# A change to a kernel

A Trainium2 kernel in Tile for eight cores. Each change is traced through the code before it is run; then its result is given, and at the end why.

## The inputs

From the reference program:

~~~python
kernel_name = 'mk_sandwich_d1_jaxref_r8_26acef'
~~~

The reference program's inputs, by name, type and shape, before any split over the cores:

~~~text
L0_attn_x: bfloat16 [4, 1024, 128]
L0_attn_Wq: bfloat16 [128, 128]
L0_attn_bq: bfloat16 [128]
L0_attn_Wk: bfloat16 [128, 128]
L0_attn_bk: bfloat16 [128]
L0_attn_Wv: bfloat16 [128, 128]
L0_attn_bv: bfloat16 [128]
L0_attn_Wo: bfloat16 [128, 128]
L0_attn_bo: bfloat16 [128]
L0_attn_rel_key: bfloat16 [256, 8]
L0_ffn_w1_w: bfloat16 [512, 128]
L0_ffn_w1_s: bfloat16 [512]
L0_ffn_w2_w: bfloat16 [512, 128]
L0_ffn_w2_s: bfloat16 [512]
L0_ffn_h1_w: bfloat16 [512, 512]
L0_ffn_h1_s: bfloat16 [512]
L0_ffn_h2_w: bfloat16 [512, 512]
L0_ffn_h2_s: bfloat16 [512]
L0_ffn_w3_w: bfloat16 [128, 512]
L0_ffn_w3_s: bfloat16 [128]
~~~

## The kernel

This version passes the check below.

~~~python
import contextlib
import re
import numpy as np
import ml_dtypes
import concourse.bass as bass
import concourse.tile as tile
from concourse import mybir
from concourse.kernels.custom_comms.mesh import tile_mesh_allgather_device
FP32 = mybir.dt.float32
I32 = mybir.dt.int32
BF16 = mybir.dt.bfloat16
ACT = mybir.ActivationFunctionType
ALU = mybir.AluOpType
SCALE = 8 ** -0.5
EPS = 1e-5
TW = 512
T0 = 128
MAGIC = 0x5F3759DF
C_ID = 0
C_EDGE = 128
C_HM = C_EDGE + 28
C_DM = C_HM + 8
C_CM = C_DM + 16
C_PM = C_CM + 128
C_RR = C_PM + 2
C_W = C_RR + 1024
ONCE = re.compile(r"(tab0|st\d|rs\d|no\d|fl\d|fc\d|pj\d|pv\d|qc\d|kc\d|vc\d|qh\d|qrc?\d|bqf|kb|hm5|EL|A|rel|T|cm|wom|bwc?|sw\d|wt\d|wc\d)(?![a-zA-Z])")
NEG = -1e30
SAFE_LO, SAFE_HI = 1e-20, 1e20
def input_shard_spec():
    return {"L0_attn_x": (("core_a", "core_b"), None, None)}
def _consts():
    p = np.arange(128)
    q, d = p // 64, p % 8
    ident = p[:, None] == p[None, :]
    c = np.arange(128)[None, :]
    rr = np.concatenate([(q[:, None] == c // 64) & (7 - i == (c % 64) // 8) & (c % 8 == d[:, None]) for i in range(8)], axis=1)
    p16, i2 = (p // 8)[:, None], (p % 8)[:, None]
    cc = np.arange(14)[None, :]
    lo = p16 == np.maximum(cc - 14 + 2 * i2, 0)
    hi = p16 == 2 + cc + 2 * i2
    hm = ((p // 8) % 8)[:, None] == np.arange(8)[None, :]
    dm = d[:, None] == (np.arange(16) % 8)[None, :]
    a = np.arange(128)[None, :]
    cm = p[:, None] <= 2 * (a % 64) + a // 64
    pm = ((p // 8) % 2)[:, None] == np.arange(2)[None, :]
    parts = [ident, lo, hi, hm, dm, cm, pm, rr]
    return np.concatenate([np.asarray(t, np.float32) for t in parts], axis=1).astype(ml_dtypes.bfloat16)
class Plan:
    HOP = 70
    SAME = {"DVE": 125, "ACT": 130, "POOL": 60, "PE": 0}
    def __init__(self, buffers):
        self.tasks, self.pool = {}, {k: list(v) for k, v in buffers.items()}
    def add(self, name, engines, ns, emit, after=(), due=0.0, take=None, free=(), at=0):
        assert name not in self.tasks, name
        self.tasks[name] = dict(
            engines=engines if isinstance(engines, tuple) else (engines,), ns=ns, emit=emit, after=tuple(after),
            due=due, take=take, free=tuple(free), at=at, order=len(self.tasks),
        )
    def run(self, fillers=None):
        todo, end, clock = dict(self.tasks), {}, {}
        self.end = end
        held, back = {}, {k: [(0, b) for b in v] for k, v in self.pool.items()}
        eng_of, order = {}, []
        engines = sorted({e for t in todo.values() for e in t["engines"]})
        clock = {e: 0 for e in engines}
        for t in todo.values():
            for a in t["after"]:
                assert a in self.tasks, a
        while todo:
            best = None
            for name, t in todo.items():
                if any(a not in end for a in t["after"]):
                    continue
                slot = None
                if t["take"]:
                    if not back[t["take"]]:
                        continue
                    slot = min(back[t["take"]])
                for e in t["engines"]:
                    ready = max([t["at"]] + [end[a] + (self.HOP if eng_of[a] != e else self.SAME[e]) for a in t["after"]])
                    if slot:
                        ready = max(ready, slot[0] + self.HOP)
                    start = max(ready, clock[e])
                    key = (start, t["due"], t["order"])
                    if best is None or key < best[0]:
                        best = (key, name, e, slot)
            assert best, sorted(todo)
            (start, _, _), name, e, slot = best
            t = todo.pop(name)
            if fillers and e == "PE" and fillers(clock[e], start):
                order.append((clock[e], len(order), "fill", None, (start - clock[e])))
            end[name], eng_of[name] = start + t["ns"], e
            clock[e] = end[name]
            if slot:
                back[t["take"]].remove(slot)
                held[t["take"], name] = slot[1]
            for kind, owner in t["free"]:
                back[kind].append((end[name], held[kind, owner]))
            order.append((start, len(order), name, e, held.get((t["take"], name))))
        self.end = end
        return order
def kernel(tc, ins, outs):
    nc = tc.nc
    x = ins["L0_attn_x"]
    rel = ins["L0_attn_rel_key"]
    out = outs[0]
    cst = nc.inline_tensor(_consts(), name="cst")
    with contextlib.ExitStack() as st:
        cp = st.enter_context(tc.tile_pool(name="cp", bufs=1))
        wk = st.enter_context(tc.tile_pool(name="wk", bufs=3))
        pp_ = st.enter_context(tc.tile_pool(name="pp_", bufs=6))
        lgp = st.enter_context(tc.tile_pool(name="lgp", bufs=1, space=bass.MemoryType.PSUM))
        msp = st.enter_context(tc.tile_pool(name="msp", bufs=1, space=bass.MemoryType.PSUM))
        avp = st.enter_context(tc.tile_pool(name="avp", bufs=1, space=bass.MemoryType.PSUM))
        tiles = {}
        def ct(shape, dt, name):
            if name not in tiles:
                tiles[name] = cp.tile(shape, dt, name=name)
            return tiles[name]
        lgs = [lgp.tile([128, 2, 512], FP32, name="lg%d" % i) for i in range(2)]
        b1s = [msp.tile([128, 512], FP32, name="b1_%d" % i) for i in range(3)]
        avb = avp.tile([128, 2, 8, 17], FP32, name="avb")
        def wide(i, dt, shape):
            v = b1s[i][:]
            if dt == BF16:
                v = v.bitcast(BF16)
            v = v[0:shape[0], 0:int(np.prod(shape[1:]))]
            return v.rearrange("p (a b) -> p a b", a=shape[1]) if len(shape) == 3 else v
        E = mybir.EngineType
        st.enter_context(tc.manual_schedule(engines={E.PE, E.Activation, E.DVE, E.SP, E.Pool}))
        V, S, G_, PE = nc.vector, nc.scalar, nc.gpsimd, nc.tensor
        Aw = ct([128, 2, 128], BF16, "Aw")
        zero = ct([128, 512], BF16, "zero")
        V.memset(zero[:], 0.0)
        T = ct([128, TW], BF16, "T")
        V.memset(T[:], 0.0)
        Vx = ct([128, 8, 8, 17], BF16, "Vx")
        V.memset(Vx[:, :, :, 16:17], 1.0)
        ones1 = ct([1, 128], BF16, "ones1")
        V.memset(ones1[:], 1.0)
        epsb = ct([128, 1], FP32, "epsb")
        V.memset(epsb[:], EPS)
        V.memset(Aw[:, 1, :], 0.0)
        rv = V.partition_id() % 2
        xt = ct([128, 8, 128], BF16, "xt")
        xv = x[0].rearrange("(n p) e -> p n e", p=128)
        C = ct([128, C_RR], BF16, "C")
        RR = ct([128, 8, 128], BF16, "RR")
        A = ct([128, 2, 2, 64], BF16, "A")
        W = {nm: ct([128, 128], BF16, nm) for nm in ("Wk", "Wq", "Wv", "Wo")}
        def ldw(nm):
            nc.sync.dma_start(out=W[nm][:], in_=ins["L0_attn_" + nm][:, :])
        nc.sync.dma_start(out=xt[:, 0:2, :], in_=xv[:, 0:2, :])
        nc.sync.dma_start(out=C[:], in_=cst[:, 0:C_RR])
        ldw("Wq")
        nc.sync.dma_start(out=xt[:, 2:4, :], in_=xv[:, 2:4, :])
        ldw("Wk")
        nc.sync.dma_start(out=RR[:].rearrange("p i c -> p (i c)"), in_=cst[:, C_RR:C_W])
        nc.sync.dma_start(out=Aw[:, 0, 0:120], in_=bass.AP(tensor=rel, offset=0, ap=[[8, 128], [1, 120]]))
        nc.sync.dma_start(out=Aw[0:114, 1, 0:120], in_=bass.AP(tensor=rel, offset=1024, ap=[[8, 114], [1, 120]]))
        ldw("Wv")
        nc.sync.dma_start(out=xt[:, 4:8, :], in_=xv[:, 4:8, :])
        ldw("Wo")
        cols = ct([128, 8], BF16, "cols")
        def col(i, src):
            G_.dma_start(out=cols[:, i:i + 1], in_=src)
            return cols[:, i:i + 1]
        def vec(nm):
            return ins[nm][:].rearrange("(p o) -> p o", o=1)
        bqc = col(0, vec("L0_attn_bq"))
        bkc = col(1, vec("L0_attn_bk"))
        r0c = col(2, bass.AP(tensor=rel, offset=0, ap=[[0, 16], [1, 8], [1, 1]]))
        Eg = ct([128, 2, 8], BF16, "Eg")
        for i in range(2):
            G_.dma_start(out=Eg[:, i, :], in_=bass.AP(tensor=rel, offset=1920 * i, ap=[[8, 16], [0, 8], [1, 8]]))
        hm5 = ct([128, 8, 64], BF16, "hm5")
        ident = C[:, C_ID:C_ID + 128]
        hmask = C[:, C_HM:C_HM + 8]
        dmask = C[:, C_DM:C_DM + 16]
        G_.tensor_copy(hm5[:], hmask.unsqueeze(2).to_broadcast([128, 8, 64]))
        bvc = col(3, vec("L0_attn_bv"))
        s3c = col(4, vec("L0_ffn_w3_s"))
        bor = ct([1, 2, 128], BF16, "bor")
        G_.dma_start(out=bor[:, 0, :], in_=ins["L0_attn_bo"][:].rearrange("(o e) -> o e", o=1))
        wn, sc = {}, {}
        for nm, wd in (("w1", 128), ("w2", 128), ("h1", 512), ("h2", 512)):
            wn[nm] = ct([128, 4, wd], BF16, nm + "n")
            nc.sync.dma_start(out=wn[nm][:], in_=ins["L0_ffn_" + nm + "_w"][:, :].rearrange("(p a) i -> p a i", a=4))
            sc[nm] = ct([128, 4], BF16, nm + "s")
            G_.dma_start(out=sc[nm][:], in_=ins["L0_ffn_" + nm + "_s"][:].rearrange("(p a) -> p a", a=4))
        w3n = ct([128, 512], BF16, "w3n")
        nc.sync.dma_start(out=w3n[:], in_=ins["L0_ffn_w3_w"][:, :])
        rg = G_.partition_id() % 2
        xo = ct([128, 4, 128], BF16, "xo")
        xov = x[0].rearrange("(k p s) e -> p k s e", k=4, s=2)
        G_.dma_start(out=xo[:], in_=xov[:, :, bass.ds(rg, 1), :].rearrange("p k s e -> p k (s e)"))
        kb = ct([128, 1], FP32, "kb")
        bqf = ct([128, 1], FP32, "bqf")
        cm = ct([128, 64], BF16, "cm")
        scf = ct([128, 4, 4], FP32, "scf")
        s3f = ct([128, 1], FP32, "s3f")
        WoM = ct([128, 2, 128], BF16, "WoM")
        st6 = ct([128, 8, 6], FP32, "st6")
        mv = ct([128, 8, 2], FP32, "mv")
        lnv = ct([128, 8], FP32, "lnv")
        rstd = ct([128, 8], FP32, "rstd")
        xn = ct([128, 8, 128], BF16, "xn")
        xnT = ct([128, 1024], BF16, "xnT")
        KT = ct([128, 1024], BF16, "KT")
        qs = ct([128, 8, 64], BF16, "qs")
        Qb = ct([128, 8, 8, 64], BF16, "Qb")
        Qr = ct([128, 8, 8, 8, 8], BF16, "Qr")
        EL = ct([128, 2, 16, 8], BF16, "EL")
        def stats(n0, n1):
            for n in range(n0, n1):
                V.bn_stats(st6[:, n, :], xt[:, n, :])
            for n in range(n0, n1):
                V.bn_aggr(mv[:, n, :], st6[:, n, :])
        def rsqrt_act(n0, n1):
            S.activation(lnv[:, n0:n1], mv[:, n0:n1, 1], ACT.Ln, bias=epsb[:])
            S.activation(rstd[:, n0:n1], lnv[:, n0:n1], ACT.Exp, scale=-0.5)
        def normal(n0, n1):
            for n in range(n0, n1):
                V.tensor_scalar(xn[:, n, :], xt[:, n, :], mv[:, n, 0:1], rstd[:, n:n + 1], op0=ALU.subtract, op1=ALU.mult)
        def affine(eng, dst, src, bias):
            if bias is None:
                S.activation(dst, src, ACT.Copy) if eng == "ACT" else V.tensor_copy(dst, src)
            elif eng == "ACT":
                S.activation(dst, src, ACT.Identity, bias=bias)
            else:
                V.tensor_scalar(dst, src, bias, None, op0=ALU.add)
        rec = ct([128, 8, 8], FP32, "rec")
        oT = ct([128, 2, 4, 128], BF16, "oT")
        u = ct([128, 4, 128], FP32, "u")
        mr = ct([128, 4], FP32, "mr")
        xn2T = ct([128, 512], BF16, "xn2T")
        wT = {
            "w1": ct([128, 512], BF16, "w1T"), "w2": ct([128, 512], BF16, "w2T"),
            "h1": ct([128, 4, 512], BF16, "h1T"), "h2": ct([128, 4, 512], BF16, "h2T"),
        }
        w3T = ct([128, 4, 128], BF16, "w3T")
        hA = ct([128, 4, 512], BF16, "hA")
        hB = ct([128, 4, 512], BF16, "hB")
        hC = ct([128, 4, 512], BF16, "hC")
        mine = ct([128, 4, 128], BF16, "mine")
        def run_pass(safe):
            plan = Plan({"lg": [0, 1], "b1": [0, 1, 2], "P": list(range(6))})
            def add(name, engines, ns, emit, after=(), **kw):
                if safe and ONCE.match(name):
                    return
                plan.add(name, engines, ns, emit, [a_ for a_ in after if not (safe and ONCE.match(a_))], **kw)
            Pt = [ct([128, 16, 64], BF16, "P%d" % i) for i in range(6)]
            def chain(name, ops, after, due, eng="DVE", **kw):
                prev = list(after)
                for i, (ns, f) in enumerate(ops):
                    nm = name if i == len(ops) - 1 else "%s.%d" % (name, i)
                    add(nm, eng, ns, lambda e, b, f=f: f(), prev, due=due, **(kw if nm == name else {}))
                    prev = [nm]
            def rsqrt_ops(v, w, name, y):
                ve, hv, t = [ct([128, w], FP32, name + nm) for nm in ("ve", "hv", "t")]
                ops = [
                    (144, lambda: (
                        V.tensor_scalar(ve[:], v, EPS, None, op0=ALU.add),
                        V.tensor_scalar(hv[:], v, -0.5, -0.5 * EPS, op0=ALU.mult, op1=ALU.add),
                    )),
                    (72, lambda: V.tensor_scalar(y.bitcast(I32), ve[:].bitcast(I32), -0.5, float(MAGIC), op0=ALU.mult, op1=ALU.add)),
                ]
                for _ in range(2):
                    if w == 1:
                        ops.append((72, lambda: V.scalar_tensor_tensor(t[:], y, hv[:, 0:1], y, op0=ALU.mult, op1=ALU.mult)))
                    else:
                        ops.append((72, lambda: V.tensor_tensor(t[:], y, y, ALU.mult)))
                        ops.append((72, lambda: V.tensor_tensor(t[:], t[:], hv[:], ALU.mult)))
                    ops.append((72, lambda: V.scalar_tensor_tensor(y, t[:], 1.5, y, op0=ALU.add, op1=ALU.mult)))
                return ops
            PEF = 0.5
            ORDER = [[0], [1, 0], [2, 0, 1], [3, 0, 1, 2], [4, 0, 3, 1, 2], [5, 0, 4, 1, 3, 2], [6, 0, 5, 1, 4, 2, 3], [7, 0, 6, 1, 5, 2, 3, 4]]
            AVO = [o[1:] + o[:1] for o in ORDER]
            seq = [(m, n) for m in range(8) for n in ORDER[m]]
            pos = {mn: p for p, mn in enumerate(seq)}
            first = [pos[m, ORDER[m][0]] for m in range(8)]
            slot = {}
            add("tab0", "ACT", 1283, lambda e, b: S.preload_act_table_set("natural_log_exp_and_others"), due=-50)
            XAT = {0: 2300, 1: 3500, 2: 5400, 3: 5400}
            for g in range(4):
                d = first[2 * g] - 8 if g else -30
                n0, cs = 2 * g, slice(256 * g, 256 * g + 256)
                if g < 2:
                    add("st%d" % g, "DVE", 620, lambda e, b, n0=n0: stats(n0, n0 + 2), ["no0"] if g else [], due=d, at=XAT[g])
                    add("rs%d" % g, "ACT", 460, lambda e, b, n0=n0: rsqrt_act(n0, n0 + 2), ["st%d" % g, "tab0"], due=d)
                elif g == 2:
                    add("st2", "DVE", 1200, lambda e, b: stats(4, 8), due=d, at=XAT[g])
                    chain("rs2", rsqrt_ops(mv[:, 4:8, 1], 4, "g4", rstd[:, 4:8]), ["st2"], d)
                add("no%d" % g, "DVE", 460, lambda e, b, n0=n0: normal(n0, n0 + 2), ["rs%d" % min(g, 2)], due=d)
                def e_flip(e, b, g=g):
                    tp = wide(b, BF16, [128, 2, 128])
                    for j in range(2):
                        PE.transpose(tp[:, j, :], xn[:, 2 * g + j, :], ident)
                add("fl%d" % g, "PE", 150, e_flip, ["no%d" % g], due=d, take="b1", at=3500)
                add("fc%d" % g, "DVE", 210, lambda e, b, cs=cs, g=g: V.tensor_copy(xnT[:, cs], wide(slot["fl%d" % g], BF16, [128, 256])), ["fl%d" % g],
                    due=d + .1, free=[("b1", "fl%d" % g)])
                def e_proj(e, b, g=g, cs=cs):
                    PE.matmul(b1s[b][:, 0:256], lhsT=W["Wq"][:], rhs=xnT[:, cs], start=True, stop=True)
                    PE.matmul(b1s[b][:, 256:512], lhsT=W["Wk"][:], rhs=xnT[:, cs], start=True, stop=True)
                def e_projv(e, b, g=g):
                    for j in range(2):
                        n = 2 * g + j
                        PE.matmul(b1s[b][:, 128 * j:128 * j + 128], lhsT=xnT[:, 128 * n:128 * n + 128], rhs=W["Wv"][:], start=True, stop=True)
                def e_qc(e, b, g=g):
                    V.tensor_scalar(
                        qs[:, 2 * g:2 * g + 2, :].unsqueeze(3),
                        b1s[slot["pj%d" % g]][:, 0:256].rearrange("p (m t s) -> p m t s", t=64, s=2)[:, :, :, bass.ds(rv, 1)],
                        bqf[:, 0:1], None, op0=ALU.add,
                    )
                def e_kc(e, b, g=g, cs=cs):
                    affine(e, KT[:, cs], b1s[slot["pj%d" % g]][:, 256:512], kb[:, 0:1])
                def e_vc(e, b, g=g, n0=n0):
                    src = b1s[slot["pv%d" % g]][:, 0:256].rearrange("p (n c d) -> p n c d", n=2, d=16)
                    affine(e, Vx[:, n0:n0 + 2, :, 0:16], src, None)
                ev = ("ACT", "DVE") if g < 2 else ("DVE",)
                add("pj%d" % g, "PE", 520 * PEF + 30, e_proj, ["fc%d" % g], due=d + .2, take="b1")
                add("pv%d" % g, "PE", 260 * PEF + 30, e_projv, ["fc%d" % g], due=d + (5 if g < 2 else 1.5), at=6000, take="b1")
                add("qc%d" % g, "DVE", 290, e_qc, ["pj%d" % g, "bqf"], due=d + .3)
                add("kc%d" % g, ev, 390, e_kc, ["pj%d" % g, "kb", "qc%d" % g], due=d + .5, free=[("b1", "pj%d" % g)])
                add("vc%d" % g, ev, 330, e_vc, ["pv%d" % g], due=d + 5, free=[("b1", "pv%d" % g)])
                for j in range(2):
                    m = 2 * g + j
                    def e_qh(e, b, m=m):
                        V.tensor_tensor(Qb[:, m], qs[:, m, :].unsqueeze(1).to_broadcast([128, 8, 64]), hm5[:], ALU.mult)
                    def e_qr(e, b, m=m):
                        for i1 in range(8):
                            PE.matmul(
                                b1s[b][:].rearrange("p (g l i) -> p g l i", g=8, l=8)[:, :, :, i1],
                                lhsT=RR[:, i1, :],
                                rhs=Qb[:, m].rearrange("p l (g i) -> p g l i", i=8)[:, :, :, i1],
                                start=True, stop=True,
                            )
                    def e_qrc(e, b, m=m):
                        affine(e, Qr[:, m].rearrange("p g l i -> p (g l i)"), b1s[slot["qr%d" % m]][:], None)
                    dm_ = d + (4 if j else 1)
                    add("qh%d" % m, "DVE", 345, e_qh, ["qc%d" % g, "hm5"], due=dm_)
                    add("qr%d" % m, "PE", 512 * PEF + 60, e_qr, ["qh%d" % m], due=dm_, at=5000, take="b1")
                    add("qrc%d" % m, ev, 560, e_qrc, ["qr%d" % m], due=dm_ + .2, free=[("b1", "qr%d" % m)])
            add("tab1", "ACT", 1283, lambda e, b: S.preload_act_table_set("exp_and_others"), ["rs0", "rs1"], due=-40)
            add("bqf", "DVE", 75, lambda e, b: V.tensor_copy(bqf[:], bqc), due=-29.8, at=3800)
            add("kb", "DVE", 75, lambda e, b: V.tensor_tensor(kb[:], bkc, r0c, ALU.add), due=-29.6, at=5050)
            add("hm5", "POOL", 10, lambda e, b: None, at=4700)
            add("EL", "DVE", 420, lambda e, b: [V.tensor_tensor(
                EL[:, i], Eg[:, i].unsqueeze(1).to_broadcast([128, 16, 8]), dmask.unsqueeze(2).to_broadcast([128, 16, 8]), ALU.mult) for i in range(2)],
                due=-26, at=5300)
            def e_A(e, b):
                src = Aw[:].rearrange("p c (i w) -> p c i w", w=16)[:, :, :, 0:8]
                for q in range(2):
                    V.tensor_copy(A[:, :, q].rearrange("p c (i d) -> p c i d", d=8), src)
            add("A", "DVE", 420, e_A, due=-26.5, at=5200)
            def e_rel(e, b):
                tp = b1s[b][:, 0:270]
                el = [EL[:, i].rearrange("p i d -> p (i d)") for i in range(2)]
                a_ = [A[:, i].rearrange("p q f -> p (q f)") for i in range(2)]
                PE.matmul(tp[:, 14:142], lhsT=a_[0], rhs=ident, start=True, stop=True)
                PE.matmul(tp[:, 142:256], lhsT=a_[1][0:114], rhs=ident[0:114, 0:114], start=True, stop=True)
                PE.matmul(tp[:, 0:14], lhsT=el[0], rhs=C[:, C_EDGE:C_EDGE + 14], start=True, stop=True)
                PE.matmul(tp[:, 256:270], lhsT=el[1], rhs=C[:, C_EDGE + 14:C_EDGE + 28], start=True, stop=True)
            add("rel", "PE", 300 * PEF + 60, e_rel, ["EL", "A"], due=-26, take="b1")
            add("T", "DVE", 410, lambda e, b: V.tensor_scalar(
                T[:, bass.ds(T0 - 14 + rv, 270)], b1s[slot["rel"]][:, 0:270], r0c, None, op0=ALU.subtract), ["rel"], due=-26, free=[("b1", "rel")])
            add("cm", "DVE", 90, lambda e, b: V.tensor_copy(cm[:], C[:, bass.ds(C_CM + rv * 64, 64)]), due=-1, at=3500)
            def scores(b, m, n):
                for q in range(2):
                    ps = slice(64 * q, 64 * q + 64)
                    PE.matmul(
                        lgs[b][:, q, :], lhsT=KT[ps, 128 * n:128 * n + 128], rhs=Qb[ps, m, :, :].rearrange("p l a -> p (l a)"),
                        start=True, stop=m - n > 2 and not safe, skip_group_check=True,
                    )
            def scores_rel(b, m, dm):
                for g in range(8):
                    t0 = T0 + 241 - 128 * dm - 16 * g
                    for q in range(2):
                        ps = slice(64 * q, 64 * q + 64)
                        PE.matmul(
                            lgs[b][:, q, :].rearrange("p (l a) -> p l a", a=64)[:, :, 8 * g:8 * g + 8],
                            lhsT=T[ps, t0:t0 + 128], rhs=Qr[ps, m, g, :, :].rearrange("p l i -> p (l i)"),
                            start=False, stop=g == 7 and not safe, skip_group_check=True,
                        )
            def mask(lg):
                for q in range(2):
                    PE.matmul(
                        lg[:, q, :].rearrange("p (l a) -> p l a", a=64), lhsT=negT[:], rhs=ident[0:64, 0:64].unsqueeze(1).to_broadcast([64, 8, 64]),
                        start=False, stop=False, skip_group_check=True,
                    )
            def shift(b, m, dm):
                if dm == 0:
                    mask(lgs[b])
                for q in range(2):
                    PE.matmul(lgs[b][:, q, :], lhsT=ones2[:], rhs=Dm[m % 2][:, 4 * q:4 * q + 4, :].rearrange("p c t -> p (c t)"),
                              start=False, stop=True, skip_group_check=True)
            if safe:
                negT = ct([64, 128], BF16, "negT")
                ones2 = ct([128, 128], BF16, "ones2")
                Dm = [ct([128, 8, 128], BF16, "Dm%d" % i) for i in range(2)]
                Lc = [ct([128, 8, 128], BF16, "Lc%d" % i) for i in range(2)]
                mx = ct([128, 8, 8], FP32, "mx")
                mt = ct([128, 8], FP32, "mt")
                add("ones2", "DVE", 100, lambda e, b: V.memset(ones2[:], 1.0))
                add("cmf", "PE", 100, lambda e, b: PE.transpose(wide(b, BF16, [64, 128]), cm[:], ident), take="b1")
                add("neg", "DVE", 200, lambda e, b: V.tensor_scalar(
                    negT[:], wide(slot["cmf"], BF16, [64, 128]), -NEG, NEG, op0=ALU.mult, op1=ALU.add), ["cmf"], free=[("b1", "cmf")])
                for p, (m, n) in enumerate(seq):
                    def e_ms(e, b, m=m, n=n):
                        scores(b, m, n)
                        if m - n <= 2:
                            scores_rel(b, m, m - n)
                        if m == n:
                            mask(lgs[b])
                    def e_mt(e, b, p=p):
                        for c in range(8):
                            PE.transpose(wide(b, BF16, [128, 8, 128])[:, c, :], Lc[p % 2][:, c, :], ident)
                    def e_mr(e, b, m=m, n=n, p=p):
                        dst = mx[:, m, :] if n == ORDER[m][0] else mt[:]
                        V.tensor_reduce(dst, wide(slot["mt%d" % p], BF16, [128, 8, 128]), axis=mybir.AxisListType.X, op=ALU.max)
                        if n != ORDER[m][0]:
                            V.tensor_tensor(mx[:, m, :], mx[:, m, :], mt[:], ALU.max)
                    add("ms%d" % p, "PE", 1500, e_ms, ["neg"], due=p, take="lg")
                    add("ml%d" % p, "ACT", 930, lambda e, b, p=p: S.activation(
                        Lc[p % 2][:].rearrange("p c t -> p (c t)"), lgs[slot["ms%d" % p]][:].rearrange("p q c -> p (q c)"), ACT.Copy),
                        ["ms%d" % p] + (["mt%d" % (p - 2)] if p >= 2 else []), due=p, free=[("lg", "ms%d" % p)])
                    add("mt%d" % p, "PE", 600, e_mt, ["ml%d" % p], due=p, take="b1")
                    add("mr%d_" % p, "DVE", 1400, e_mr, ["mt%d" % p] + (["mr%d_" % (p - 1)] if p else []), due=p, free=[("b1", "mt%d" % p)])
                for m in range(8):
                    def e_D(e, b, m=m):
                        for c in range(8):
                            V.tensor_scalar(Dm[m % 2][:, c, :], ident, mx[:, m, c:c + 1], -1.0, op0=ALU.mult, op1=ALU.mult)
                    add("D%d" % m, "DVE", 1500, e_D, ["mr%d_" % pos[m, ORDER[m][-1]], "ones2"] + (["sx%d" % pos[m - 2, n] for n in range(m - 1)] if m >= 2 else []), due=m)
            for p, (m, n) in enumerate(seq):
                dm = m - n
                def e_sc(e, b, m=m, n=n):
                    scores(b, m, n)
                def e_sr(e, b, m=m, dm=dm, p=p):
                    scores_rel(slot["sc%d" % p], m, dm)
                def e_ex(e, b, p=p):
                    S.activation(
                        Pt[b][:].rearrange("p h a -> p (h a)"), lgs[slot["sc%d" % p]][:].rearrange("p q c -> p (q c)"), ACT.Exp, scale=SCALE)
                def e_av(e, b, m=m, n=n, p=p):
                    av = avb[:, m % 2]
                    for c in range(8):
                        PE.matmul(
                            av[:, c, :], lhsT=Pt[slot["ex%d" % p]][:, 2 * c:2 * c + 2, :].rearrange("p h a -> p (h a)"), rhs=Vx[:, n, c, :],
                            start=n == AVO[m][0] and c == 0, stop=n == AVO[m][-1], skip_group_check=True,
                        )
                add("sc%d" % p, "PE", 512 * PEF + 60, e_sc, ["kc%d" % (n // 2), "qh%d" % m] + (["D%d" % m] + (["sc%d" % (p - 1)] if p else []) if safe else []), due=p, take="lg")
                last = "sc%d" % p
                if dm <= 2:
                    last = "sr%d" % p
                    add(last, "PE", 512 * PEF, e_sr, ["sc%d" % p, "T", "qrc%d" % m], due=p - .5)
                if safe:
                    add("sx%d" % p, "PE", 1500, lambda e, b, m=m, dm=dm, p=p: shift(slot["sc%d" % p], m, dm), [last, "D%d" % m], due=p)
                    last = "sx%d" % p
                add("ex%d" % p, "ACT", 930, e_ex, [last, "tab1"] + (["ex%d" % (p - 1)] if safe and p else []), due=p, take="P", free=[("lg", "sc%d" % p)])
                pr = "ex%d" % p
                if dm == 0 and not safe:
                    pr = "mk%d" % m
                    add(pr, "DVE", 640, lambda e, b, p=p: V.tensor_tensor(
                        Pt[slot["ex%d" % p]][:], Pt[slot["ex%d" % p]][:], cm[:].unsqueeze(1).to_broadcast([128, 16, 64]), ALU.mult), ["ex%d" % p, "cm"], due=p + 2)
                i = AVO[m].index(n)
                before = "av%d_%d" % (m, i - 1) if i else ("av%d_%d" % (m - 1, m - 1) if m else None)
                deps = [pr, "vc%d" % (n // 2)] + ([before] if before else [])
                if i == 0 and m >= 1:
                    deps.append("on%d" % (m - 1))
                add("av%d_%d" % (m, i), "PE", 280, e_av, deps, due=p + 2.2, free=[("P", "ex%d" % p)])
            for m in range(8):
                k = m // 2
                oS = ct([128, 8, 16], BF16, "oS%d" % m)
                d = pos[m, ORDER[m][-1]] + 4
                def e_on(e, b, m=m, oS=oS):
                    av = avb[:, m % 2]
                    V.reciprocal(rec[:, m, :], av[:, :, 16])
                    V.tensor_tensor(oS[:], av[:, :, 0:16], rec[:, m, :].unsqueeze(2).to_broadcast([128, 8, 16]), ALU.mult)
                def e_oc(e, b, m=m, k=k):
                    V.tensor_copy(oT[:, :, k, 64 * (m % 2):64 * (m % 2) + 64], wide(slot["of%d" % m], BF16, [128, 128]).rearrange("p (q a) -> p q a", a=64))
                add("on%d" % m, "DVE", 360, e_on, ["av%d_%d" % (m, m)], due=d)
                add("of%d" % m, "PE", 90, lambda e, b, oS=oS: PE.transpose(wide(b, BF16, [128, 128]), oS[:].rearrange("p c d -> p (c d)"), ident),
                    ["on%d" % m], due=d + .2, take="b1")
                add("oc%d" % m, "DVE", 190, e_oc, ["of%d" % m], due=d + .4, free=[("b1", "of%d" % m)])
            add("wom", "POOL", 1200, lambda e, b: [
                G_.tensor_scalar(WoM[:, i, :], W["Wo"][:], C[:, C_PM + i:C_PM + i + 1], None, op0=ALU.mult) for i in range(2)], at=6500, due=1)
            add("bw", "PE", 80, lambda e, b: PE.matmul(wide(b, FP32, [1, 128]), lhsT=bvc, rhs=W["Wo"][:], start=True, stop=True), due=5, take="b1", at=9000)
            add("bwc", "DVE", 200, lambda e, b: V.tensor_copy(bor[:, 1, :], wide(slot["bw"], FP32, [1, 128])), ["bw"], due=5, free=[("b1", "bw")])
            for k in range(4):
                d = pos[2 * k + 1, ORDER[2 * k + 1][-1]] + 5
                s6, m2, s6b, m2b = [ct([128, w], FP32, "%s_%d" % (nm, k)) for nm, w in (("s6", 6), ("m2", 2), ("s6b", 6), ("m2b", 2))]
                y1, y2 = ct([128, 1], FP32, "y1_%d" % k), ct([128, 1], FP32, "y2_%d" % k)
                xn2 = ct([128, 128], BF16, "xn2_%d" % k)
                def ao(k=k):
                    return b1s[slot["ao%d" % k]][:, 0:128]
                def e_ao(e, b, k=k, ao=ao):
                    for i in range(2):
                        PE.matmul(ao(), lhsT=oT[:, i, k, :], rhs=WoM[:, i, :], start=i == 0, stop=False)
                    for i in range(2):
                        PE.matmul(ao(), lhsT=ones1[:], rhs=bor[:, i, :], start=False, stop=i == 1)
                add("ao%d" % k, "PE", 4 * 128 * PEF + 30, e_ao, ["oc%d" % (2 * k), "oc%d" % (2 * k + 1), "wom", "bwc"], due=d, take="b1")
                chain("l1%d" % k, [
                    (205, lambda s6=s6, ao=ao: V.bn_stats(s6[:], ao())),
                    (78, lambda s6=s6, m2=m2: V.bn_aggr(m2[:], s6[:])),
                ] + rsqrt_ops(m2[:, 1:2], 1, "o%d" % k, y1[:]), ["ao%d" % k], d + .1)
                add("u%d" % k, "DVE", 205, lambda e, b, k=k, y1=y1, ao=ao: V.scalar_tensor_tensor(
                    u[:, k, :], ao(), y1[:, 0:1], xo[:, k, :], op0=ALU.mult, op1=ALU.add), ["l1%d" % k], due=d + .1, free=[("b1", "ao%d" % k)])
                add("mr%d" % k, "DVE", 72, lambda e, b, k=k, m2=m2, y1=y1: V.tensor_tensor(mr[:, k:k + 1], m2[:, 0:1], y1[:], ALU.mult), ["l1%d" % k], due=d + 2)
                chain("l2%d" % k, [
                    (205, lambda k=k, s6b=s6b: V.bn_stats(s6b[:], u[:, k, :])),
                    (78, lambda s6b=s6b, m2b=m2b: V.bn_aggr(m2b[:], s6b[:])),
                ] + rsqrt_ops(m2b[:, 1:2], 1, "p%d" % k, y2[:]) + [
                    (225, lambda k=k, xn2=xn2, m2b=m2b, y2=y2: V.tensor_scalar(
                        xn2[:], u[:, k, :], m2b[:, 0:1], y2[:, 0:1], op0=ALU.subtract, op1=ALU.mult)),
                ], ["u%d" % k], d + .2)
                add("xf%d" % k, "PE", 90, lambda e, b, xn2=xn2: PE.transpose(wide(b, BF16, [128, 128]), xn2[:], ident), ["l2%d" % k], due=d + .3, take="b1")
                add("xc%d" % k, "DVE", 190, lambda e, b, k=k: V.tensor_copy(xn2T[:, 128 * k:128 * k + 128], wide(slot["xf%d" % k], BF16, [128, 128])),
                    ["xf%d" % k], due=d + .4, free=[("b1", "xf%d" % k)])
            def e_scale(nm, i, a):
                if a == 0:
                    if nm == "w2":
                        G_.tensor_scalar(scf[:, i, :], sc[nm][:], 0.5, None, op0=ALU.mult)
                    else:
                        G_.tensor_copy(scf[:, i, :], sc[nm][:])
                G_.tensor_scalar(wn[nm][:, a, :], wn[nm][:, a, :], scf[:, i, a:a + 1], None, op0=ALU.mult)
            for i, nm in enumerate(("w1", "w2")):
                for a in range(4):
                    add("s%s%d" % (nm, a), "POOL", 600 + 150 * (a == 0), lambda e, b, nm=nm, i=i, a=a: e_scale(nm, i, a), due=2 + i, at=8500,
                        after=["s%s%d" % (nm, a - 1)] if a else [])
            def e_w3(e, b):
                for i, nm in enumerate(("h1", "h2")):
                    G_.tensor_copy(scf[:, 2 + i, :], sc[nm][:])
                G_.tensor_copy(s3f[:], s3c)
                G_.tensor_scalar(w3n[:], w3n[:], s3f[:, 0:1], None, op0=ALU.mult)
            add("sw3", "POOL", 2000, e_w3, due=10, at=11000)
            jobs = [(wT[nm][:], [wn[nm][:, a, :] for a in range(4)], ["s%s3" % nm], 15) for nm in ("w1", "w2")]
            for j, nm in enumerate(("h1", "h2")):
                for bb in range(4):
                    jobs.append((wT[nm][:, bb, :], [wn[nm][:, a, bb::4] for a in range(4)], [], 17 + 4 * j + bb))
            jobs.append((w3T[:].rearrange("p a b -> p (a b)"), [w3n[:, bb::4] for bb in range(4)], ["sw3"], 30))
            for i, (dst, srcs, deps, d) in enumerate(jobs):
                def e_wt(e, b, srcs=srcs):
                    tp = wide(b, BF16, [128, 4, 128])
                    for x_, s_ in enumerate(srcs):
                        PE.transpose(tp[:, x_, :], s_, ident)
                add("wt%d" % i, "PE", 512 * PEF + 30, e_wt, deps, due=d, take="b1", at=14000)
                add("wc%d" % i, "DVE", 345, lambda e, b, dst=dst, i=i: V.tensor_copy(dst, wide(slot["wt%d" % i], BF16, [128, 512])), ["wt%d" % i], due=d, free=[("b1", "wt%d" % i)])
            add("tab2", "ACT", 1283, lambda e, b: S.preload_act_table_set("gelu_and_others"), ["ex35"], due=36)
            xdep = lambda t0, t1: ["xc%d" % k for k in range(t0 // 128, -(-t1 // 128))]
            SIL = ((0, 256), (256, 384), (384, 512))
            before = []
            for t0, t1 in SIL:
                w = t1 - t0
                nb = min(4, 512 // w)
                for o0 in range(0, 4, nb):
                    nm = "%d_%d" % (t0, o0)
                    th = ct([128, 512], FP32, "th" + nm)
                    late = t0 == 384
                    d = {0: 25, 256: 34, 384: 39}[t0]
                    def e_si(e, b, nm_, t0=t0, t1=t1, w=w, nb=nb, o0=o0):
                        for j in range(nb):
                            PE.matmul(b1s[b][:, j * w:j * w + w], lhsT=wT[nm_][:, 128 * (o0 + j):128 * (o0 + j) + 128], rhs=xn2T[:, t0:t1], start=True, stop=True)
                    def e_th(e, b, nm=nm, th=th):
                        S.activation(th[:], b1s[slot["sa" + nm]][:], ACT.Tanh, scale=0.5)
                    def e_g1(e, b, nm=nm, th=th):
                        V.scalar_tensor_tensor(th[:], th[:], 1.0, b1s[slot["sa" + nm]][:], op0=ALU.add, op1=ALU.mult)
                    def e_g2(e, b, nm=nm, th=th, o0=o0, nb=nb, t0=t0, t1=t1, w=w):
                        V.tensor_tensor(
                            hA[:, o0:o0 + nb, t0:t1], th[:].rearrange("p (o t) -> p o t", t=w),
                            b1s[slot["sb" + nm]][:].rearrange("p (o t) -> p o t", t=w), ALU.mult)
                    add("sa" + nm, "PE", 512 * PEF + 40, lambda e, b, f=e_si: f(e, b, "w1"), xdep(t0, t1) + ["wc0"] + before, due=d, take="b1")
                    add("th" + nm, "ACT", 500, e_th, ["sa" + nm, "tab1"] + (["tab2"] if late else []), due=d)
                    add("g1" + nm, "DVE", 660, e_g1, ["th" + nm], due=d, free=[("b1", "sa" + nm)])
                    add("sb" + nm, "PE", 512 * PEF + 40, lambda e, b, f=e_si: f(e, b, "w2"), ["sa" + nm, "th" + nm, "wc1"], due=d, take="b1")
                    add("g2" + nm, "DVE", 660, e_g2, ["g1" + nm, "sb" + nm], due=d, free=[("b1", "sb" + nm)])
                    before = ["sb" + nm] if safe else []
            HID = ((0, 256), (256, 384), (384, 512))
            gdep = {0: ["g20_0", "g20_2"], 256: ["g2256_0"], 384: ["g2384_0"]}
            for li, (nm, src, dst) in enumerate((("h1", hA, hB), ("h2", hB, hC))):
                for t0, t1 in HID:
                    w = t1 - t0
                    for o0 in range(0, 4, 2):
                        key = "%s_%d_%d" % (nm, t0, o0)
                        d = 37 + 4 * li + t0 / 100 + o0 / 10
                        deps = (gdep[t0] + ["wc%d" % i for i in range(2, 6)]) if li == 0 else (
                            ["ge%s_%d_%d_%d" % ("h1", t0, o, j) for o in (0, 2) for j in range(2)] + ["wc%d" % i for i in range(6, 10)])
                        def e_hd(e, b, nm=nm, src=src, t0=t0, t1=t1, w=w, o0=o0):
                            for j in range(2):
                                for bb in range(4):
                                    PE.matmul(lgs[b][:, j, 0:w], lhsT=wT[nm][:, bb, 128 * (o0 + j):128 * (o0 + j) + 128], rhs=src[:, bb, t0:t1], start=bb == 0, stop=bb == 3)
                        add("hd" + key, "PE", 8 * w * PEF, e_hd, deps + (["tab2"] if safe else []), due=d, take="lg", at=0)
                        for j in range(2):
                            def e_ge(e, b, key=key, nm=nm, dst=dst, t0=t0, t1=t1, w=w, o0=o0, j=j):
                                si = ("h1", "h2").index(nm) + 2
                                S.activation(dst[:, o0 + j, t0:t1], lgs[slot["hd" + key]][:, j, 0:w], ACT.Gelu, scale=scf[:, si, o0 + j:o0 + j + 1])
                            add("ge%s_%d" % (key, j), "ACT", w * .833 + 150, e_ge, ["hd" + key, "tab2", "sw3"], due=d,
                                free=[("lg", "hd" + key)] if j else [])
            for k in range(4):
                t0 = 0 if k < 2 else 128 * k
                d = 46 + k
                s6, m2, y3, mm = [ct([128, w], FP32, "%s_%d" % (nm, k)) for nm, w in (("s6c", 6), ("m2c", 2), ("y3", 1), ("mm", 1))]
                tf = ct([128, 128], FP32, "tf_%d" % k)
                def fp(k=k):
                    return b1s[slot["fp%d" % k]][:, 0:128]
                def e_fp(e, b, k=k, fp=fp):
                    for bb in range(4):
                        PE.matmul(fp(), lhsT=hC[:, bb, 128 * k:128 * k + 128], rhs=w3T[:, bb, :], start=bb == 0, stop=bb == 3)
                deps = ["geh2_%d_%d_%d" % (t0, o, j) for o in (0, 2) for j in range(2)] + ["wc%d" % i for i in range(11)]
                add("fp%d" % k, "PE", 512 * PEF + 30, e_fp, deps, due=d, take="b1")
                chain("f1%d" % k, [
                    (205, lambda s6=s6, fp=fp: V.bn_stats(s6[:], fp())),
                    (78, lambda s6=s6, m2=m2: V.bn_aggr(m2[:], s6[:])),
                ] + rsqrt_ops(m2[:, 1:2], 1, "f%d" % k, y3[:]), ["fp%d" % k], d)
                add("f2%d" % k, "DVE", 205, lambda e, b, k=k, fp=fp, y3=y3, tf=tf: V.scalar_tensor_tensor(
                    tf[:], fp(), y3[:, 0:1], u[:, k, :], op0=ALU.mult, op1=ALU.add), ["f1%d" % k], due=d, free=[("b1", "fp%d" % k)])
                chain("f3%d" % k, [
                    (72, lambda mm=mm, m2=m2, y3=y3: V.tensor_tensor(mm[:], m2[:, 0:1], y3[:], ALU.mult)),
                    (72, lambda mm=mm, k=k: V.tensor_tensor(mm[:], mm[:], mr[:, k:k + 1], ALU.add)),
                ], ["f1%d" % k], d)
                add("f4%d" % k, "DVE", 225, lambda e, b, k=k, tf=tf, mm=mm: V.tensor_scalar(
                    mine[:, k, :], tf[:], mm[:, 0:1], None, op0=ALU.subtract), ["f2%d" % k, "f3%d" % k], due=d)
            def filler(t0, t1):
                return t1 - t0 > 240 and t1 < plan.end.get("ex0", 1e9)
            junk = avb[:].rearrange("p s c d -> p (s c d)")[:, 0:256]
            every = [ct([128, 8, 128], BF16, "every%d" % k) for k in range(4)]
            okall = ct([128, 8, 8], FP32, "okall")
            ov = out[:, :, :].rearrange("b (k p s) e -> k p b (s e)", k=4, s=2)
            cc = None
            for k in range(4):
                def e_send(e, b, k=k):
                    cc.remote_dma_broadcast_einops(every[k][:], mine[:, k, :], remote_sem=cc.sems[k], repeat="R p f -> S p R f")
                    cc.wait_inc(cc.sems[k], 16, acquire=[every[k][:]])
                def e_out(e, b, k=k):
                    nc.sync.dma_start(out=ov[k], in_=every[k][:].rearrange("p (b s) e -> p b (s e)", s=2))
                add("send%d" % k, "POOL", 2500, e_send, ["f4%d" % k], due=60 + k)
                add("out%d" % k, "SP", 600, e_out, ["send%d" % k], due=60 + k)
            if not safe:
                ok, okm = ct([128, 64], FP32, "ok"), ct([128, 8], FP32, "okm")
                onesf = ct([128, 1], FP32, "onesf")
                recf = rec[:].rearrange("p m c -> p (m c)")
                def e_okm(e, b):
                    V.memset(okm[:], 0.0)
                    V.memset(onesf[:], 1.0)
                def e_oks(e, b):
                    cc.remote_dma_broadcast_einops(okall[:], okm[:], remote_sem=cc.sems[4], repeat="R p f -> S p R f")
                    cc.wait_inc(cc.sems[4], 16, acquire=[okall[:]])
                add("okm", "DVE", 100, e_okm, due=30, at=20000)
                chain("ok", [
                    (120, lambda: V.tensor_scalar(ok[:], recf, SAFE_LO, None, op0=ALU.is_ge)),
                    (140, lambda: V.scalar_tensor_tensor(ok[:], recf, SAFE_HI, ok[:], op0=ALU.is_le, op1=ALU.mult)),
                    (120, lambda: V.tensor_reduce(okm[:, 0:1], ok[:], axis=mybir.AxisListType.X, op=ALU.add)),
                ], ["on%d" % m for m in range(8)] + ["okm"], 41)
                add("oks", "POOL", 2500, e_oks, ["ok"], due=41)
                add("okr", "DVE", 200, lambda e, b: V.tensor_reduce(ok[:, 0:1], okall[:], axis=mybir.AxisListType.XY, op=ALU.add), ["oks"], due=60)
                add("okp", "PE", 100, lambda e, b: PE.matmul(b1s[b][0:1, 0:1], lhsT=ok[:, 0:1], rhs=onesf[:], start=True, stop=True), ["okr"], due=60, take="b1")
                add("bad", "DVE", 100, lambda e, b: V.tensor_scalar(
                    bad[:], b1s[slot["okp"]][0:1, 0:1], 65535.5, None, op0=ALU.is_lt), ["okp"], due=60, free=[("b1", "okp")])
            order = plan.run(None if safe else filler)
            with tc.collective(replica_groups=[list(range(8))], shared_outs=[t[:] for t in every] + [okall[:]], sems=5) as cc:
                for start_t, _, name, e, b in sorted(order):
                    if name == "fill":
                        for _ in range(int(b // 230)):
                            PE.matmul(junk, lhsT=zero[:, 0:128], rhs=zero[:, 0:256], start=True, stop=True, skip_group_check=True)
                        continue
                    if b is not None:
                        slot[name] = b
                    plan.tasks[name]["emit"](e, b)
        bad = ct([1, 1], I32, "bad")
        run_pass(False)
        flag = nc.values_load(bad[0:1, 0:1], min_val=0, max_val=1)
        with tc.If(flag != 0):
            run_pass(True)
~~~

## The check

Each version is built for the chip and then run in the instruction-level simulator with its race detector on. The run must end, and the outputs must be finite and agree with the reference within bounds. A version can fail by a data race, a semaphore race, a deadlock, NaN or inf, wrong values, a read of memory that it has not written, or a refusal by the build. The simulator fills memory that was never written with NaN and refuses most reads of bytes that still belong to an earlier tile. Tile gives a tile its slot at its first write; tiles of one tag take their slots in the order in which the code first writes them, while other ready work may be reordered; a deadlock over slots is found when the kernel is built.

## Change 1, to the kernel above

~~~diff
--- before.py
+++ after.py
@@ -26,7 +26,7 @@
 C_W = C_RR + 1024
 ONCE = re.compile(r"(tab0|st\d|rs\d|no\d|fl\d|fc\d|pj\d|pv\d|qc\d|kc\d|vc\d|qh\d|qrc?\d|bqf|kb|hm5|EL|A|rel|T|cm|wom|bwc?|sw\d|wt\d|wc\d)(?![a-zA-Z])")
 NEG = -1e30
-SAFE_LO, SAFE_HI = 1e-20, 1e20
+SAFE_LO, SAFE_HI = 1e10, 1e20
 def input_shard_spec():
     return {"L0_attn_x": (("core_a", "core_b"), None, None)}
 def _consts():
~~~

### Trace

1. The diff has one hunk. `SAFE_LO, SAFE_HI` goes from `1e-20, 1e20` to `1e10, 1e20`. `SAFE_LO` is read once, in the `ok` chain of the fast pass. No buffer, bank, tag, shape or semaphore changes, and the instruction list is the same apart from one immediate.

2. Effect on the flag. `V.tensor_scalar(ok[:], recf, SAFE_LO, None, op0=ALU.is_ge)` compares reciprocals of softmax sums with 1e10. Ordinary inputs give sums far above 1e-10, so `ok` is 0 in all 64 columns. `okm[:, 0:1]` becomes 0, and all eight slots of `okall` hold 0. `okp` gives 0, and `0 < 65535.5` sets `bad` to 1. Before the change the sum was 8·128·64 = 65536 and `bad` was 0. So `tc.If(flag != 0)` is now taken. All cores sum the same broadcast values, so none skips the second collective alone.

3. The question becomes whether `run_pass(True)` works when executed. It was built before too, so planner asserts and space are unchanged. `ONCE` drops one-time tasks: `sw10` to `sw23` and `sw3` go, so the in-place scaling of `wn` and `w3n` is not applied twice. `cmf` survives because `cm` is followed by a letter; `mr0_` differs from `mr0`. `KT`, `Qb`, `Qr`, `T`, `Vx`, `WoM`, `bor`, `wT`, `scf` and `xo` keep their fast-pass contents and have no writer among the remaining tasks.

4. Mask by hand. `cm` [128,64] is transposed into [64,128]; `negT` is 1·1e30−1e30 = 0 where allowed and −1e30 where masked. `mask` multiplies it by the 64×64 identity repeated over 8 heads, so key p, query a gets `negT[a,p]`. All values are finite, and 0·(−1e30) is zero.

5. Maximum. At p=0, (0,0): `scores` opens both banks of `lgs[b]`, `scores_rel` and `mask` add, `ml0` copies to `Lc[0]`, `mt0` transposes eight 128-column chunks (1024 bf16 = 2 KiB, one bank), and `mr0_` writes `mx[:,0,:]`. For m=1 the order is [1,0]: p=1 writes `mx[:,1,:]`, p=2 goes through `mt` and a max. At p=35, (7,4) merges into `mx[:,7,:]`. The `mr` tasks are chained, and `Lc[p % 2]` waits for `mt` of p−2. Each query has an allowed key, so its maximum is a real score.

6. Can the missing `stop` in `e_ms` spoil ACT's read? The flag has no observable hardware effect and a synchronised partial read is allowed, per the Trainium skill's PSUM page. Tile orders the read behind the matmuls.

7. Shift. `Dm[:,c,:]` is the diagonal of −max. The maximum came from bf16 `Lc`, so it is exact in bf16. `ones2` sums the diagonal: column t of chunk c gets −`mx[t,c]`, chunks 4q..4q+3 in bank q, N=512. Exp then sees about 0 or less; masked entries give 0, replacing `mk`. `D2` waits for `sx` of m=0, and `D7` for six of m=5, so `Dm[m % 2]` is not replaced early.

8. Do row tiles collide? `scores_rel` with q=1 uses rows 64–127 into bank 1, and `mask` uses rows 0–63 into bank 1. The skill's PSUM page forbids different row tiles in one bank at once. Between them stands `mask` q=0: 512 columns on rows 0–63, bank 0. The last q=1 `scores_rel` streams 64 columns and starts earlier, and matmuls complete in program order, so it has drained before mask q=1 streams. `shift` uses all 128 rows.

9. `av` groups: `start` only at c=0 of the first n clears the bank's bits, and `on%d` of m−1 precedes it through `deps.append`. Every later first write finds clear bits and overwrites. No fillers run in the safe pass.

10. The second collective reuses `every` while the first pass's `out` DMA may still read it on another core. `tc.collective(... shared_outs=[t[:] for t in every] + [okall[:]], sems=5)` declares those buffers; its ready protocol and semaphore clearing are not printed, and the Trainium skill does not say. Locally Tile orders both writes of `out`. This stays the open point.

11. Weighing. The change forces the fallback, which recomputes attention with a subtracted maximum and rewrites `out` with the same function. No fault was found in its data flow. The riskiest new access is the second broadcast into `every`, covered only by the `shared_outs` declaration; next is the mask's bank 1 write, closed by the intervening mask in bank 0. The forecast is a pass, slower than before.

Verdict before the run: it passes the check (chance of passing: 77 in 100).

### Result

The version failed with a data race.

~~~text
concourse.bass_interp.WorkerRaceCondition: Worker process crashed during simulation: 1 (exit code 1), 2 (exit code 1), 3 (exit code 1), 4 (exit code 1), 5 (exit code 1), 6 (exit code 1), 7 (exit code 1), 8 (exit code 1)
Worker 1 raised bass_rust.PsumBankConflict: PSUM bank conflict (core 0): PE WRITE(lg0_112) and the earlier PE WRITE(lg0_112) both use PSUM bank 1, partitions 0-31, and nothing orders them: the earlier instruction is PE instruction #2085 and engine PE is only synchronized with PE instructions through #2049. PSUM collision: two Tensor Engine matmuls from different row tiles (stationary operands at SBUF partitions 64 and 0, tiling mode 64x128) write the same PSUM bank quadrant (partitions 0-127 and 0-127) without ordering. The PE array runs different row tiles of one tiling mode concurrently; on  [cut]
Prior Instruction I-1779 :  PE Matmult out=[dt.float32@lg0_112_set+568:[[1024, 128], [64, 8], [1, 8]]] in=[dt.bfloat16@Qr_203_set+262592:[[4096, 64], [1, 64]], dt.bfloat16@T_123_set+33025:[[512, 64], [1, 128]]] start_tensor_calc=False stop_tensor_calc=False tile_size=(64, 128) tile_position=(64, 0) ldweights=False  layer=timed_kernel
Current Instruction I-1781 :  PE Matmult out=[dt.float32@lg0_112_set+512:[[1024, 128], [1, 512]]] in=[dt.bfloat16@C_135_set:[[310, 64], [0, 8], [1, 64]], dt.bfloat16@negT_1748_set:[[128, 64], [1, 128]]] start_tensor_calc=False stop_tensor_calc=False tile_size=(64, 128) tile_position=(0, 0) ldweights=False  update:S[PE_88]+=20 layer=timed_kernel
Prior Instruction Traceback:
File "kernel.py", line 672, in kernel
run_pass(True)
File "kernel.py", line 667, in run_pass
plan.tasks[name]["emit"](e, b)
File "kernel.py", line 413, in e_ms
scores_rel(b, m, m - n)
~~~

## Trying a fix

The message names two TensorE writes to `lg0`, PSUM bank 1: I-1779, stationary `T` at SBUF partition 64, and I-1781, stationary `negT` at partition 0, both in tiling mode 64x128. Its sentence after "on" is cut. In `e_ms`, the last q=1 matmul of `scores_rel` comes first, then `mask` q=0 in bank 0, then `mask` q=1 in bank 1 from row tile 0. Step 8 saw this pair but took streaming order as ordering, which it is not between row tiles. `SAFE_LO = 1e10` sets the flag and so executes this latent fault. The repair must give each bank one row tile: `negT` needs a copy at partitions 64-127 and an identity block there. Changing `mask` itself also mends its use in `shift`. The other `lgs` matmuls use a matching half or all 128 rows.

~~~diff
--- before.py
+++ after.py
@@ -387,5 +387,6 @@
                 for q in range(2):
                     PE.matmul(
-                        lg[:, q, :].rearrange("p (l a) -> p l a", a=64), lhsT=negT[:], rhs=ident[0:64, 0:64].unsqueeze(1).to_broadcast([64, 8, 64]),
+                        lg[:, q, :].rearrange("p (l a) -> p l a", a=64), lhsT=negT[64 * q:64 * q + 64, :],
+                        rhs=ident[64 * q:64 * q + 64, 64 * q:64 * q + 64].unsqueeze(1).to_broadcast([64, 8, 64]),
                         start=False, stop=False, skip_group_check=True,
                     )
@@ -397,5 +398,6 @@
                               start=False, stop=True, skip_group_check=True)
             if safe:
-                negT = ct([64, 128], BF16, "negT")
+                negT = ct([128, 128], BF16, "negT")
+                cmd = ct([128, 2, 64], BF16, "cmd")
                 ones2 = ct([128, 128], BF16, "ones2")
                 Dm = [ct([128, 8, 128], BF16, "Dm%d" % i) for i in range(2)]
@@ -404,7 +406,8 @@
                 mt = ct([128, 8], FP32, "mt")
                 add("ones2", "DVE", 100, lambda e, b: V.memset(ones2[:], 1.0))
-                add("cmf", "PE", 100, lambda e, b: PE.transpose(wide(b, BF16, [64, 128]), cm[:], ident), take="b1")
+                add("cmd", "DVE", 100, lambda e, b: V.tensor_copy(cmd[:], cm[:].unsqueeze(1).to_broadcast([128, 2, 64])))
+                add("cmf", "PE", 100, lambda e, b: PE.transpose(wide(b, BF16, [128, 128]), cmd[:].rearrange("p s a -> p (s a)"), ident), ["cmd"], take="b1")
                 add("neg", "DVE", 200, lambda e, b: V.tensor_scalar(
-                    negT[:], wide(slot["cmf"], BF16, [64, 128]), -NEG, NEG, op0=ALU.mult, op1=ALU.add), ["cmf"], free=[("b1", "cmf")])
+                    negT[:], wide(slot["cmf"], BF16, [128, 128]), -NEG, NEG, op0=ALU.mult, op1=ALU.add), ["cmf"], free=[("b1", "cmf")])
                 for p, (m, n) in enumerate(seq):
                     def e_ms(e, b, m=m, n=n):
~~~

Bank 0 now takes 64-row matmuls only from partitions 0-63 and bank 1 only from 64-127, with the same mask values. The new tile `cmd` adds 256 bytes per partition, and its task name escapes `ONCE`. Two risks were hidden by the first fault: `shift` switches to 128 rows in the same bank, as `e_ao` also changes row count within one bank, and the second collective reuses `every`. Both seem likely to hold, so a pass is favoured. Chance of passing: 77 in 100.

The patched version passed the check.

The run confirms that the conflict in bank 1 is gone and that the fallback, with its K=128 `shift` matmuls and second broadcasts into `every`, ends with accepted outputs; the patched version was not run on a chip. The patch cures the fault: the two half-height row tiles no longer meet in one bank, and no wait is added between the score and mask matmuls. One row tile per bank was one repair and not, as the try's "must" says, the only one: a real wait between the two writes would order them too. The patch costs one DVE copy, for which `cmf` now waits, and the 256 bytes of `cmd`, keeps `SAFE_LO` at 1e10, and mends both uses of `mask`.

## Why change 1 failed

The Trainium skill's PSUM page gives the rule: matmuls from different row tiles must not access one PSUM bank at the same time, and software must order them. Tile gives two TensorE accesses to one bank queue order only.

Before the change these lines were protected because the flag stayed 0 and the arm that holds `mask` was built but not executed.

On a chip the hazard class is real, with error 1004 or wrong sums. Whether these two overlap is unclear (not run): a 512-column matmul stands between them, and the skill states in-order completion.

The trace in hindsight. Step 8 found the exact pair and dismissed it: "matmuls complete in program order, so it has drained before mask q=1 streams". It counted queue order plus an intervening matmul in the other bank as ordering, although the page it cited asks for synchronisation by software. It also did not follow the same sequence into `shift`, where `mask(lgs[b])` comes after `sr` for dm 0, so its closing sentence, "`shift` uses all 128 rows", is true only of the `ones2` matmuls.

Step 3 holds: it rests only the planner asserts and the space on the earlier build, and it asks whether the arm works when executed. Step 11's claim that the mask's bank 1 write is "closed by the intervening mask in bank 0" fell with step 8, and with it the ranking of the second broadcast as the riskiest access and the forecast of a pass.

Step 10's open point, the second broadcast into `every`, was left alone by the patch. The patched version still takes the fallback and passes, so the check found no race there. In steps 2, 5 and 7 the recounted numbers (65536 for the old sum, (7,4) as the pair at p=35, six `sx` for m=5) hold.

To carry over. When a change makes a never-executed branch run, list for each PSUM bank the stationary start partitions of successive matmuls; writes from two different row tiles of one tiling mode, of whatever height, that meet in one bank and quadrant need real ordering, and an intervening matmul on another bank is not accepted as that by the checker.
